# A change to a kernel

A Trainium2 kernel in Tile for eight cores. Each change is traced through the code before it is run; then its result is given, and at the end why.

## The inputs

From the reference program:

~~~python
kernel_name = 'mk_conv_seq_d2_conv_nchw128_168794'
~~~

The reference program's inputs, by name, type and shape, before any split over the cores:

~~~text
x: bfloat16 [4, 128, 64, 64]
L0_conv_g_w: bfloat16 [64, 128]
L0_conv_g_b: bfloat16 [64]
L0_conv_theta_w: bfloat16 [64, 128]
L0_conv_theta_b: bfloat16 [64]
L0_conv_phi_w: bfloat16 [64, 128]
L0_conv_phi_b: bfloat16 [64]
L0_conv_W_w: bfloat16 [128, 64]
L0_conv_W_b: bfloat16 [128]
L1_conv_Wq: bfloat16 [128, 128]
L1_conv_bq: bfloat16 [128]
L1_conv_Wk: bfloat16 [128, 128]
L1_conv_bk: bfloat16 [128]
L1_conv_Wv: bfloat16 [128, 128]
L1_conv_bv: bfloat16 [128]
~~~

## The kernel

This version passes the check below.

~~~python
import concourse.bass as bass
import concourse.tile as tile
from concourse import mybir
from concourse.libnrt import (
    TRN2_NUM_CORES_PER_NODE,
    PhysicalAddress,
    get_dma_mask_from_physical,
    logical_to_physical_core_id,
)
import numpy as np
import ml_dtypes
BF = mybir.dt.bfloat16
F32 = mybir.dt.float32
ALU = mybir.AluOpType
ACTF = mybir.ActivationFunctionType
ET = mybir.EngineType
NODE = TRN2_NUM_CORES_PER_NODE
def input_shard_spec():
    return {}
def _same_map():
    a = [logical_to_physical_core_id(l, 0, trn_type="TRN2") for l in range(NODE)]
    b = [logical_to_physical_core_id(l, 1, trn_type="TRN2") for l in range(NODE)]
    return a == b
def _peer(arm, rank):
    lg = arm.logical - arm.logical % 8 + rank
    ph = logical_to_physical_core_id(lg, arm.node_id_4 & 1, trn_type="TRN2")
    pa = PhysicalAddress.from_phys(ph)
    return pa.rid, pa.pnc, get_dma_mask_from_physical(arm.pa.phys, ph)
def kernel(tc: tile.TileContext, ins: dict, outs: list) -> None:
    nc = tc.nc
    from contextlib import ExitStack
    with ExitStack() as st:
        _body(tc, nc, ins, outs[0], st)
def _body(tc, nc, ins, out, st):
    cst = st.enter_context(tc.sbuf_pool(name="cst", bufs=1))
    ppool = st.enter_context(tc.sbuf_pool(name="pp", bufs=6))
    wk = st.enter_context(tc.sbuf_pool(name="wk", bufs=2))
    ps_pool = st.enter_context(tc.psum_pool(name="ps", bufs=3))
    acc_pool = st.enter_context(tc.psum_pool(name="acc", bufs=1))
    def T(shape, dt, name):
        return cst.tile(shape, dt, name=name)
    idt = nc.inline_tensor(np.eye(128, dtype=ml_dtypes.bfloat16), name="idt")
    ident = T([128, 128], BF, "ident")
    wnat = T([128, 3, 128], BF, "wnat")
    wn0 = T([64, 3, 128], BF, "wn0")
    wwn = T([128, 128], BF, "wwn")
    warm = T([128, 512], BF, "warm")
    nc.vector.memset(warm[:], 1.0)
    nc.gpsimd.dma_start(out=wn0[:, 0, :], in_=ins["L0_conv_theta_w"][:, :])
    nc.gpsimd.dma_start(out=wn0[:, 1, :], in_=ins["L0_conv_phi_w"][:, :])
    nc.scalar.dma_start(out=ident[:], in_=idt[:, :])
    pid = nc.sync.partition_id()
    xv = ins["x"].rearrange("b c (h y) w -> c b h (y w)", h=2)
    b_, h_ = pid // 2, pid % 2
    o_ = 1 - h_
    xo0 = T([128, 512], BF, "xo0")
    xoR = T([128, 3, 512], BF, "xoR")
    xtA = T([128, 4, 512], BF, "xtA")
    def ldx(dst, hh, a, n):
        nc.sync.dma_start(out=dst.rearrange("p (a b t) -> p a b t", a=1, b=1),
                          in_=xv[:, bass.ds(b_, 1), bass.ds(hh, 1), a:a + n])
    ldx(xo0[:], h_, 0, 512)
    ldx(xoR[:].rearrange("p a t -> p (a t)"), h_, 512, 1536)
    ldx(xtA[:].rearrange("p a t -> p (a t)"), o_, 0, 2048)
    xo = [xo0[:]] + [xoR[:, j, :] for j in range(3)]
    xs = xo + [xtA[:, j, :] for j in range(4)]
    thb = T([128, 1], BF, "thb")
    gb = T([128, 2], BF, "gb")
    wb = T([128, 1], BF, "wb")
    bq = T([128, 1], BF, "bq")
    bv = T([128, 1], BF, "bv")
    def col(name):
        return ins[name].rearrange("(p o) -> p o", o=1)
    nc.scalar.dma_start(out=thb[0:64, :], in_=col("L0_conv_theta_b"))
    nc.scalar.dma_start(out=thb[64:128, :], in_=col("L0_conv_theta_b"))
    nc.scalar.dma_start(out=wn0[:, 2, :], in_=ins["L0_conv_g_w"][:, :])
    g = [T([128, 4, 66], BF, f"g{j}") for j in range(8)]
    v = [T([128, 4, 130], BF, f"v{j}") for j in range(8)]
    for j in range(8):
        nc.gpsimd.memset(g[j][:, :, 64:66], 1.0)
    nc.gpsimd.memset(gb[:], 0.0)
    for j in range(8):
        nc.gpsimd.memset(v[j][:, :, 128:130], 1.0)
    nc.sync.dma_start(out=wwn[:, 0:64], in_=ins["L0_conv_W_w"][:, :])
    nc.sync.dma_start(out=wwn[:, 64:128], in_=ins["L0_conv_W_w"][:, :])
    nc.sync.dma_start(out=wnat[:, 0, :], in_=ins["L1_conv_Wq"][:, :])
    nc.sync.dma_start(out=wnat[:, 1, :], in_=ins["L1_conv_Wv"][:, :])
    nc.sync.dma_start(out=wnat[:, 2, :], in_=ins["L1_conv_Wk"][:, :])
    nc.sync.dma_start(out=gb[0:64, 0:1], in_=col("L0_conv_g_b"))
    nc.sync.dma_start(out=wb[:], in_=col("L0_conv_W_b"))
    nc.sync.dma_start(out=bq[:], in_=col("L1_conv_bq"))
    nc.sync.dma_start(out=bv[:], in_=col("L1_conv_bv"))
    ones = T([128, 2], BF, "ones")
    nc.vector.memset(ones[:], 1.0)
    NB = 8
    x1o = [T([128, 512], BF, f"x1o{j}") for j in range(4)]
    x1t = [T([128, 512], BF, f"x1t{j}") for j in range(4)]
    W8 = [256] * (NB - 1) + [260]
    rbuf = [T([128, 8, W8[j]], BF, f"rbuf{j}") for j in range(NB)]
    stat = rbuf[NB - 1][:, :, 256:260]
    for j in range(NB):
        nc.gpsimd.memset(rbuf[j][:].rearrange("p a t -> p (a t)").bitcast(F32), 0.0)
    nc.gpsimd.memset(stat, 1.0)
    coll = st.enter_context(
        tc.collective(
            replica_groups=[list(range(8))],
            shared_outs=[t[:] for t in x1t + rbuf + v[4:]],
            sems=8 + NB,
        )
    )
    arms = NODE if _same_map() else 4 * NODE
    def bits(m):
        return bin(m).count("1")
    def send_x1(j):
        for arm in tc.SwitchCoreId([ET.Pool], n=arms):
            rid, pnc, mask = _peer(arm, (arm.logical % 8) ^ 1)
            coll.remote_dma_fused([
                bass.RemoteDMATransfer(
                    dma_engine_mask=mask, srcs=[x1o[j][:]],
                    dsts=[bass.Dst(x1t[j][:], rid=rid, pnc=pnc, write_sem=coll.sems[j].sem)],
                ),
            ])
    def send_v(j):
        for arm in tc.SwitchCoreId([ET.Pool], n=arms):
            rid, pnc, mask = _peer(arm, (arm.logical % 8) ^ 1)
            coll.remote_dma_fused([
                bass.RemoteDMATransfer(
                    dma_engine_mask=mask, srcs=[v[j][:]],
                    dsts=[bass.Dst(v[4 + j][:], rid=rid, pnc=pnc, write_sem=coll.sems[4 + NB + j].sem)],
                ),
            ])
            coll.wait_inc(coll.sems[j], bits(mask), acquire=[x1t[j][:]])
            coll.wait_inc(coll.sems[4 + NB + j], bits(mask), acquire=[v[4 + j][:]])
    def send_out(j):
        for arm in tc.SwitchCoreId([ET.Pool], n=arms):
            r = arm.logical % 8
            if r:
                rid, pnc, mask = _peer(arm, 0)
                coll.remote_dma_fused([
                    bass.RemoteDMATransfer(
                        dma_engine_mask=mask, srcs=[rbuf[j][:, 0, :]],
                        dsts=[bass.Dst(rbuf[j][:, r, :], rid=rid, pnc=pnc, write_sem=coll.sems[4 + j].sem)],
                    )
                ])
            else:
                me = arm.pa.phys
                lg0 = arm.logical
                tot = 0
                for o in range(1, 8):
                    po = logical_to_physical_core_id(lg0 + o, arm.node_id_4 & 1, trn_type="TRN2")
                    tot += bits(get_dma_mask_from_physical(po, me))
                coll.wait_inc(coll.sems[4 + j], tot, acquire=[rbuf[j][:]])
    def PS(name):
        return ps_pool.tile([128, 1024], F32, name="ps", tag="ps")
    def AB(k):
        return acc_pool.tile([128, 512], F32, name=f"acc{k}", tag=f"acc{k}")
    wT = T([128, 3, 128], BF, "wT")
    wT1 = T([128, 2, 128], BF, "wT1")
    wwT = T([128, 2, 128], BF, "wwT")
    wbt = T([128, 1], F32, "wbt")
    ksc = T([128, 1], F32, "ksc")
    bqf = T([128, 1], F32, "bqf")
    thf = T([128, 1], F32, "thf")
    bvf = T([128, 1], F32, "bvf")
    def warmup(n, m=512):
        p = AB(0)
        for k in range(n):
            nc.tensor.matmul(p[:, 0:m], warm[:, 0:128], warm[:, 0:m], start=True, stop=True)
    def prep0():
        warmup(6)
        pw = [ps_pool.tile([128, 16, 128], BF, name="pw", tag="ps") for _ in range(2)]
        for k in range(2):
            for d in range(2):
                nc.tensor.transpose(pw[k][:, 0, d * 64:d * 64 + 64], wn0[:, k, :], ident[0:64, 0:64])
        nc.vector.tensor_copy(wT[:, 0, :], pw[0][:, 0, :])
        nc.scalar.copy(wT[:, 1, :], pw[1][:, 0, :])
        nc.vector.tensor_copy(thf[:], thb[:])
        warmup(3, 128)
    def prep_g():
        pg = acc_pool.tile([128, 8, 128], BF, name="pg", tag="acc0")
        nc.tensor.transpose(pg[:, 0, 0:64], wn0[:, 2, :], ident[0:64, 0:64])
        nc.vector.tensor_copy(wT[:, 2, 0:64], pg[:, 0, 0:64])
    def prep1():
        pw2 = ps_pool.tile([128, 16, 128], BF, name="pw2", tag="ps")
        for k in range(2):
            nc.tensor.transpose(pw2[:, k, :], wnat[:, k, :], ident[:])
        nc.tensor.transpose(pw2[:, 2, :], wwn[:], ident[:])
        nc.vector.memset(wwT[:], 0.0)
        nc.vector.tensor_copy(wT1[:], pw2[:, 0:2, :])
        nc.vector.tensor_copy(wwT[0:64, 0, :], pw2[0:64, 2, :])
        nc.vector.tensor_copy(wwT[64:128, 1, :], pw2[64:128, 2, :])
    def prep2():
        pw3 = PS("pw3")
        nc.tensor.matmul(pw3[:, 0:2], wwT[:, 0, :], gb[:], start=True, stop=False, skip_group_check=True)
        nc.tensor.matmul(pw3[:, 4:6], wnat[:, 2, :], ones[:], start=False, stop=True, skip_group_check=True)
        nc.vector.tensor_scalar(wbt[:], pw3[:, 0:1], wb[:], None, op0=ALU.add)
        nc.vector.tensor_scalar(ksc[:], pw3[:, 4:5], float(128.0 ** -0.5), None, op0=ALU.mult)
        nc.vector.tensor_copy(bqf[:], bq[:])
        nc.vector.tensor_copy(bvf[:], bv[:])
    th = [T([128, 512], BF, f"th{j}") for j in range(4)]
    ph = [T([128, 512], BF, f"ph{j}") for j in range(8)]
    q1 = [T([128, 512], BF, f"q1{j}") for j in range(4)]
    x1s = x1o + x1t
    def first():
        p0, p1, p2 = PS("p"), PS("p"), PS("p")
        nc.tensor.matmul(p0[:, 0:256], wT[:, 0, :], xo[0][:, 0:256], start=True, stop=True)
        nc.tensor.matmul(p1[:, 0:256], wT[:, 0, :], xo[0][:, 256:512], start=True, stop=True)
        nc.tensor.matmul(p2[:, 0:256], wT[:, 1, :], xo[0][:, 0:256], start=True, stop=True)
        pb = AB(1)
        nc.tensor.matmul(pb[:, 0:256], wT[:, 1, :], xo[0][:, 256:512], start=True, stop=True)
        nc.vector.tensor_scalar(th[0][:, 0:256], p0[:, 0:256], thb[:], None, op0=ALU.add)
        nc.scalar.activation(th[0][:, 256:512], p1[:, 0:256], ACTF.Identity, bias=thf[:])
        nc.scalar.copy(ph[0][:, 0:256], p2[:, 0:256])
        nc.vector.tensor_copy(ph[0][:, 256:512], pb[:, 0:256])
    def theta1():
        p = AB(1)
        nc.tensor.matmul(p[:], wT[:, 0, :], xo[1], start=True, stop=True)
        nc.vector.tensor_scalar(th[1][:], p[:], thb[:], None, op0=ALU.add)
    def phi1():
        p = AB(1)
        nc.tensor.matmul(p[:], wT[:, 1, :], xo[1], start=True, stop=True)
        nc.vector.tensor_copy(ph[1][:], p[:])
    def g_early(j):
        p = AB(j)
        for k in range(4):
            nc.tensor.matmul(p[:, 64 * k:64 * k + 64], xs[j][:, k * 128:(k + 1) * 128],
                             wT[:, 2, 0:64], start=(k == 0), stop=(k == 3), skip_group_check=True)
        nc.vector.tensor_copy(g[j][:, :, 0:64], p[:, 0:256].rearrange("p (k i) -> p k i", k=4))
    def proj_theta(j):
        p = PS("p")
        nc.tensor.matmul(p[:, 0:512], wT[:, 0, :], xo[j], start=True, stop=True)
        nc.vector.tensor_scalar(th[j][:], p[:, 0:512], thb[:], None, op0=ALU.add)
    def proj_kv(j, phi=True):
        p = PS("p")
        if phi:
            nc.tensor.matmul(p[:, 0:512], wT[:, 1, :], xs[j], start=True, stop=True)
        for k in range(4):
            nc.tensor.matmul(p[:, 512 + 64 * k:576 + 64 * k], xs[j][:, k * 128:(k + 1) * 128],
                             wT[:, 2, 0:64], start=(k == 0), stop=(k == 3), skip_group_check=True)
        if phi:
            nc.vector.tensor_copy(ph[j][:], p[:, 0:512])
        nc.vector.tensor_copy(g[j][:, :, 0:64], p[:, 512:768].rearrange("p (k i) -> p k i", k=4))
    G = []
    seg_first, seg_last, seg_kind, bank = set(), set(), {}, {}
    l0n = [0] * 4
    def A(n, qb):
        for _ in range(n):
            G.append(("0", qb, l0n[qb]))
            l0n[qb] += 1
    nseg = {}
    seg_no = [0]
    fin = [False]
    def B(qq, *chs, start=True, end=True):
        for k, ch in enumerate(chs):
            i = len(G)
            G.append(("1", qq, ch))
            if k == 0 and start:
                seg_first.add(i)
                seg_no[0] += 1
            bank[i] = seg_no[0] % 2 if fin[0] and qq > 3 or 3 in chs else 1
            if k == len(chs) - 1 and end:
                seg_last.add(i)
                seg_kind[i] = nseg.get(qq, 0)
                nseg[qq] = nseg.get(qq, 0) + 1
    for _ in range(4):
        A(2, 0); A(2, 1)
    A(8, 0); A(8, 1)
    A(2, 2); B(0, 0, 4); A(2, 2); B(1, 0, 4); A(2, 2); B(2, 0, 4, end=False); A(2, 2); B(2, 1, 5, start=False)
    A(2, 2); B(3, 0, 4, end=False); A(2, 2); B(3, 1, 5, start=False); A(4, 2)
    A(2, 3); B(0, 1, 5); A(2, 3); B(1, 1, 5); A(2, 3); B(4, 0, 4, end=False); A(2, 3); B(4, 1, 5, 2, 6, start=False)
    A(2, 3); B(5, 0, 4, 1, 5, end=False); A(2, 3); B(5, 2, 6, start=False); A(4, 3)
    fin[0] = True
    seg_no[0] = 1
    B(0, 2, 6); B(1, 2, 6); B(2, 2, 6); B(3, 2, 6); B(6, 0, 4, 1, 5, 2, 6, 3, 7)
    for qq in range(6):
        B(qq, 3, 7)
    B(7, 0, 4, 1, 5, 2, 6, 3, 7)
    NG = len(G)
    assert NG == 128 and l0n == [16] * 4
    cover = {}
    for k in G:
        assert k not in cover
        cover[k] = 1
    e0 = [G.index(("0", qb, 15)) for qb in range(4)]
    pst, pt, acc = {}, {}, {}
    part = {}
    done = set()
    def S(i):
        L, qb, c = G[i]
        p = PS("p")
        pst[i] = p
        if L == "0":
            ch, half = divmod(c, 2)
            for t in range(2):
                k = half * 2 + t
                lo = 64 * t
                nc.tensor.matmul(p[:, t * 512:(t + 1) * 512], ph[ch][lo:lo + 64, k * 128:(k + 1) * 128],
                                 th[qb][lo:lo + 64, :], start=True, stop=True)
        else:
            assert ("q", qb // 2) in done, (i, G[i])
            qs = q1[qb // 2][:, (qb % 2) * 256:(qb % 2) * 256 + 256]
            for k in range(4):
                nc.tensor.matmul(p[:, k * 256:(k + 1) * 256], x1s[c][:, k * 128:(k + 1) * 128], qs,
                                 start=(k % 2 == 0), stop=(k % 2 == 1), skip_group_check=True)
    def EXP(i):
        pt[i] = ppool.tile([128, 1024], BF, name="pt", tag="pt")
        nc.scalar.activation(pt[i][:], pst.pop(i)[:], ACTF.Exp)
    def PV(i):
        L, qb, c = G[i]
        p = pt.pop(i)
        if L == "0":
            if c == 0:
                acc["0", qb] = AB(1 if qb == 1 else 0)
            a = acc["0", qb]
            ch, half = divmod(c, 2)
            for t in range(2):
                k = half * 2 + t
                for s in range(4):
                    nc.tensor.matmul(a[:, s * 128:s * 128 + 65], p[:, t * 512 + s * 128:t * 512 + (s + 1) * 128],
                                     g[ch][:, k, 0:65], start=(c == 0 and t == 0 and s == 0),
                                     stop=(c == 15 and t == 1), skip_group_check=True)
        else:
            assert ("v", c) in done, (i, G[i])
            f, l = i in seg_first, i in seg_last
            split = qb == 7
            if f:
                acc["1", qb] = [AB(0), AB(1)] if split else [AB(bank[i])] * 2
            a = acc["1", qb]
            for k in range(4):
                for s in range(2):
                    o = a[s][:, 0:129] if split else a[s][:, s * 256:s * 256 + 129]
                    nc.tensor.matmul(o, p[:, k * 256 + s * 128:k * 256 + (s + 1) * 128],
                                     v[c][:, k, 0:129], start=(f and k == 0 and (s == 0 or split)),
                                     stop=(l and k == 3), skip_group_check=True)
            if l:
                seg_end(qb, seg_kind[i], nseg[qb])
    rstat = T([128, 32], F32, "rstat")
    ysb, yT = {}, {}
    def TB(qb, bf=False):
        k = 0 if qb in (0, 3) else 1
        return acc_pool.tile([128, 8, 128], BF, name="ptr", tag=f"acc{k}") if bf else AB(k)
    def l0_norm(qb):
        a = acc["0", qb][:].rearrange("p (s e) -> p s e", s=4)
        rc = rstat[:, 4 * qb:4 * qb + 4].unsqueeze(2)
        nc.vector.reciprocal(rc, a[:, :, 64:65])
        y = wk.tile([128, 4, 64], BF, name="y", tag="y")
        nc.vector.tensor_tensor(y[:], a[:, :, 0:64], rc.to_broadcast([128, 4, 64]), op=ALU.mult)
        ysb[qb] = y
    def l0_tr(qb):
        p = TB(qb, True)
        y = ysb.pop(qb)
        for s in range(2):
            nc.tensor.transpose(p[:, s, :], y[:, 2 * s:2 * s + 2, :].rearrange("p a i -> p (a i)"), ident[:])
        t = wk.tile([128, 2, 128], BF, name="yT", tag="yT")
        nc.vector.tensor_copy(t[:], p[:, 0:2, :])
        yT[qb] = t
    def l0_w(qb):
        p = TB(qb)
        t = yT.pop(qb)
        for s in range(4):
            nc.tensor.matmul(p[:, s * 128:(s + 1) * 128], wwT[:, s % 2, :], t[:, s // 2, :],
                             start=(s == 0), stop=(s == 3), skip_group_check=True)
        nc.vector.scalar_tensor_tensor(x1o[qb][:], p[:, 0:512], wbt[:], xo[qb], op0=ALU.add, op1=ALU.add)
        send_x1(qb)
    def l1_q(qb):
        p = TB(qb)
        nc.tensor.matmul(p[:, 0:512], wT1[:, 0, :], x1o[qb][:], start=True, stop=True)
        nc.vector.tensor_scalar(q1[qb][:], p[:, 0:512], bqf[:], ksc[:], op0=ALU.add, op1=ALU.mult)
        done.add(("q", qb))
    def l1_v(ch):
        p = TB(ch)
        for k in range(4):
            nc.tensor.matmul(p[:, 128 * k:128 * k + 128], x1s[ch][:, k * 128:(k + 1) * 128],
                             wT1[:, 1, :], start=(k == 0), stop=(k == 3), skip_group_check=True)
        nc.vector.tensor_copy(v[ch][:, :, 0:128], p[:, 0:512].rearrange("p (k i) -> p k i", k=4))
        send_v(ch)
        done.add(("v", ch))
        done.add(("v", ch + 4))
    osb = {}
    order = []
    def seg_end(qq, k, n):
        if qq == 7:
            o = wk.tile([128, 2, 128], BF, name="o", tag="o")
            a = acc["1", qq]
            rc = [wk.tile([128, 1], F32, name="rc", tag=f"rc{s}") for s in range(2)]
            for s in (1, 0):
                nc.vector.reciprocal(rc[s][:], a[s][:, 128:129])
            nc.scalar.activation(o[:, 1, :], a[1][:, 0:128], ACTF.Identity, scale=rc[1][:])
            nc.vector.tensor_scalar(o[:, 0, :], a[0][:, 0:128], rc[0][:], None, op0=ALU.mult)
            for s in range(2):
                nc.vector.tensor_copy(stat[:, 0, 1 + s:2 + s], a[s][:, 128:129])
            osb[qq] = o
            return
        a = acc["1", qq][0][:].rearrange("p (s e) -> p s e", s=2)[:, :, 0:129]
        if k < n - 1:
            if k == 0:
                part[qq] = T([128, 2, 129], F32, f"part{qq}")
                nc.vector.tensor_copy(part[qq][:], a)
            else:
                nc.vector.tensor_tensor(part[qq][:], a, part[qq][:], op=ALU.add)
            return
        o = wk.tile([128, 2, 128], BF, name="o", tag="o")
        if k:
            t = part[qq][:]
            nc.vector.tensor_tensor(t, a, t, op=ALU.add)
            a = t
        rc = rstat[:, 16 + 2 * qq:18 + 2 * qq].unsqueeze(2)
        nc.vector.reciprocal(rc, a[:, :, 128:129])
        nc.vector.tensor_tensor(o[:], a[:, :, 0:128], rc.to_broadcast([128, 2, 128]), op=ALU.mult)
        osb[qq] = o
        order.append(qq)
    ov = out.rearrange("b c (h q y) w -> q c b h (y w)", h=2, q=NB)
    def early_stat():
        c1 = wk.tile([128, 30], F32, name="c1", tag="c1")
        nc.vector.tensor_scalar(c1[:], rstat[:, 0:30], 1e-25, None, op0=ALU.is_ge)
        c2 = wk.tile([128, 30], F32, name="c2", tag="c2")
        nc.vector.scalar_tensor_tensor(c2[:], rstat[:, 0:30], 1e25, c1[:], op0=ALU.is_le, op1=ALU.mult)
        nc.vector.tensor_reduce(stat[:, 0, 0:1], c2[:], mybir.AxisListType.X, op=ALU.min)
    lastp = []
    def pre_last():
        for s in range(2):
            p = PS("p")
            nc.tensor.matmul(p[:, 0:128], ident[:], x1o[3][:, 256 + s * 128:384 + s * 128], start=True, stop=False)
            lastp.append(p)
    def l1_out(qq):
        if qq == 7:
            o = osb.pop(qq)
            for s in range(2):
                nc.tensor.matmul(lastp[s][:, 0:128], o[:, s, :], ident[:], start=False, stop=True)
            nc.vector.tensor_scalar(rbuf[qq][:, 0, 0:128], lastp[0][:, 0:128], bvf[:], None, op0=ALU.add)
            nc.scalar.activation(rbuf[qq][:, 0, 128:256], lastp[1][:, 0:128], ACTF.Identity, bias=bvf[:])
        else:
            p = ps_pool.tile([128, 16, 128], BF, name="ptr", tag="ps")
            o = osb.pop(qq)
            for s in range(2):
                nc.tensor.transpose(p[:, s, :], o[:, s, :], ident[:])
            nc.vector.scalar_tensor_tensor(rbuf[qq][:, 0, :], p[:, 0:2, :].rearrange("p s q -> p (s q)"), bv[:],
                                           x1o[qq // 2][:, (qq % 2) * 256:(qq % 2) * 256 + 256],
                                           op0=ALU.add, op1=ALU.add)
        send_out(qq)
        rv = rbuf[qq][:].rearrange("p (b h) t -> p h b t", b=4)
        for h in range(2):
            eng = nc.scalar if qq == 7 and h else nc.sync
            eng.dma_start(out=ov[qq][:, :, h, :], in_=rv[:, h, :, 0:256])
    tasks = {}
    def at(step, fn, *a):
        tasks.setdefault(step, []).append((fn, a))
    for c, step in ((2, 3), (3, 7), (4, 9), (5, 11), (6, 13), (7, 15)):
        at(step, proj_kv, c)
    at(17, prep1)
    at(19, prep2)
    at(21, proj_theta, 2)
    at(23, proj_theta, 3)
    for qb in range(4):
        e = e0[qb] + 1
        d = ((0, 2, 4, 6), (0, 1, 4, 8), (0, 1, 4, 8), (0, 1, 2, 3))[qb]
        at(e, l0_norm, qb)
        at(e + d[0], l0_tr, qb)
        at(e + d[1], l0_w, qb)
        at(e + d[2], l1_q, qb)
        at(e + d[3], l1_v, qb)
    LA = 2
    with tc.manual_schedule(engines={ET.PE, ET.Activation, ET.DVE}):
        prep0()
        first()
        ns = 0
        pend, pend2 = [], []
        for i in range(-LA, NG):
            while ns < NG and (ns <= i + LA or (ns <= i + LA + 1 and ns and G[ns][0] == "0" and G[ns][2] % 2)):
                S(ns)
                EXP(ns)
                ns += 1
            if i == -LA:
                prep_g()
                theta1()
                g_early(0)
            if i == 0:
                phi1()
            if i == 1:
                g_early(1)
            late = []
            for fn, a in tasks.pop(i, []):
                if fn is l0_norm:
                    fn(*a)
                else:
                    late.append((fn, a))
            if i == NG - 1:
                for qq in pend2 + pend:
                    l1_out(qq)
                pend2, pend = [], []
                early_stat()
                pre_last()
            if i >= 0:
                PV(i)
                for fn, a in late:
                    fn(*a)
                for qq in pend2:
                    l1_out(qq)
                pend2, pend = pend, list(order)
                order.clear()
        l1_out(7)
    assert not tasks and not order
    ok1 = T([128, 8, 3], F32, "ok1")
    ok2 = T([128, 8, 3], BF, "ok2")
    okn = T([1, 1], F32, "okn")
    flag = T([1, 1], mybir.dt.int32, "flag")
    nc.vector.tensor_scalar(ok1[:], stat[:, :, 0:3], 1e-25, None, op0=ALU.is_ge)
    nc.vector.scalar_tensor_tensor(ok2[:], stat[:, :, 0:3], 1e25, ok1[:], op0=ALU.is_le, op1=ALU.mult)
    pf = AB(1)
    nc.tensor.matmul(pf[0:1, 0:24], ones[:, 0:1], ok2[:].rearrange("p a t -> p (a t)"), start=True, stop=True)
    nc.vector.tensor_reduce(okn[:], pf[0:1, 0:24], mybir.AxisListType.X, op=ALU.add)
    nc.vector.tensor_scalar(flag[:], okn[:], 3071.5, None, op0=ALU.is_lt)
    bad = nc.values_load(flag[0:1, 0:1], min_val=0, max_val=1)
    with tc.If(bad > 0, preferred_fallthrough_block=False):
        _max_shifted(tc, nc, ins, out, ps_pool, acc_pool, dict(
            wT=wT, wT1=wT1, wwT=wwT, wbt=wbt, ksc=ksc, bqf=bqf, bvf=bvf, thf=thf, ident=ident, wn0=wn0))
def _max_shifted(tc, nc, ins, out, ps_pool, acc_pool, w):
    from contextlib import ExitStack
    with ExitStack() as st:
        pool = st.enter_context(tc.sbuf_pool(name="fb", bufs=1))
        def T(shape, dt, name):
            return pool.tile(shape, dt, name=name)
        x1d = nc.dram_tensor("x1_scratch", [128, 4096], BF)
        xf = ins["x"].rearrange("b c y w -> c b (y w)")
        of = out.rearrange("b c y w -> c b (y w)")
        fx = T([128, 4096], BF, "fx")
        fS = T([128, 4096], F32, "fS")
        fP = T([128, 4096], BF, "fP")
        fT = T([128, 8, 128], BF, "fT")
        ya = T([128, 128], F32, "ya")
        xq = T([128, 128], BF, "xq")
        q = T([128, 128], BF, "q")
        y = T([128, 128], BF, "y")
        zT = T([128, 128], BF, "zT")
        res = T([128, 128], BF, "res")
        mx = T([128, 1], F32, "mx")
        rs = T([128, 1], F32, "rs")
        ident = w["ident"][:]
        def PS():
            return ps_pool.tile([128, 1024], F32, name="ps", tag="ps")
        def PB():
            return ps_pool.tile([128, 16, 128], BF, name="ptr", tag="ps")
        def attend():
            for j in range(4):
                p = PS()
                for t in range(2):
                    c = j * 1024 + t * 512
                    nc.tensor.matmul(p[:, t * 512:(t + 1) * 512], q[:], fx[:, c:c + 512], start=True, stop=True)
                nc.scalar.copy(fS[:, j * 1024:(j + 1) * 1024], p[:])
            nc.vector.tensor_reduce(mx[:], fS[:], mybir.AxisListType.X, op=ALU.max)
            nc.vector.tensor_scalar(mx[:], mx[:], -1.0, None, op0=ALU.mult)
            nc.scalar.activation(fP[:], fS[:], ACTF.Exp, bias=mx[:], accum_out=rs[:])
            nc.vector.memset(ya[:], 0.0)
            with tc.For_i(0, 8) as j:
                p = PB()
                for k in range(4):
                    nc.tensor.transpose(p[:, k, :], fP[:, bass.ds(j * 512 + k * 128, 128)], ident)
                    nc.tensor.transpose(p[:, 4 + k, :], fx[:, bass.ds(j * 512 + k * 128, 128)], ident)
                nc.scalar.copy(fT[:], p[:, 0:8, :])
                a = acc_pool.tile([128, 512], F32, name="acc0", tag="acc0")
                for k in range(4):
                    nc.tensor.matmul(a[:, 0:128], fT[:, k, :], fT[:, 4 + k, :], start=(k == 0), stop=(k == 3))
                nc.vector.tensor_tensor(ya[:], a[:, 0:128], ya[:], op=ALU.add)
            nc.vector.reciprocal(rs[:], rs[:])
            nc.vector.tensor_scalar(y[:], ya[:], rs[:], None, op0=ALU.mult)
            p = PB()
            nc.tensor.transpose(p[:, 0, :], y[:], ident)
            nc.scalar.copy(zT[:], p[:, 0, :])
        with tc.For_i(0, 4) as b:
            nc.sync.dma_start(out=fx[:].rearrange("p (a t) -> p a t", a=1), in_=xf[:, bass.ds(b, 1), :])
            with tc.For_i(0, 32) as t:
                nc.sync.dma_start(out=xq[:].rearrange("p (a t) -> p a t", a=1),
                                  in_=xf[:, bass.ds(b, 1), bass.ds(t * 128, 128)])
                p = PS()
                nc.tensor.matmul(p[:, 0:128], w["wT"][:, 0, :], xq[:], start=True, stop=True)
                nc.vector.tensor_scalar(y[:], p[:, 0:128], w["thf"][:], None, op0=ALU.add)
                p = PS()
                nc.tensor.matmul(p[:, 0:128], w["wn0"][:, 1, :], y[0:64, :], start=True, stop=True)
                nc.vector.tensor_copy(q[:], p[:, 0:128])
                attend()
                p = PS()
                nc.tensor.matmul(p[0:64, 0:128], w["wT"][:, 2, 0:64], zT[:], start=True, stop=True)
                nc.scalar.copy(y[0:64, :], p[0:64, 0:128])
                p = PS()
                nc.tensor.matmul(p[:, 0:128], w["wwT"][0:64, 0, :], y[0:64, :], start=True, stop=True)
                nc.vector.scalar_tensor_tensor(res[:], p[:, 0:128], w["wbt"][:], xq[:], op0=ALU.add, op1=ALU.add)
                nc.sync.dma_start(out=x1d[:, bass.ds(t * 128, 128)], in_=res[:])
            nc.sync.dma_start(out=fx[:], in_=x1d[:, :])
            with tc.For_i(0, 32) as t:
                nc.sync.dma_start(out=xq[:], in_=x1d[:, bass.ds(t * 128, 128)])
                p = PS()
                nc.tensor.matmul(p[:, 0:128], w["wT1"][:, 0, :], xq[:], start=True, stop=True)
                nc.vector.tensor_scalar(q[:], p[:, 0:128], w["bqf"][:], w["ksc"][:], op0=ALU.add, op1=ALU.mult)
                attend()
                p = PS()
                nc.tensor.matmul(p[:, 0:128], w["wT1"][:, 1, :], zT[:], start=True, stop=True)
                nc.vector.scalar_tensor_tensor(res[:], p[:, 0:128], w["bvf"][:], xq[:], op0=ALU.add, op1=ALU.add)
                nc.sync.dma_start(out=of[:, bass.ds(b, 1), bass.ds(t * 128, 128)],
                                  in_=res[:].rearrange("p (a t) -> p a t", a=1))
~~~

## The check

Each version is built for the chip and then run in the instruction-level simulator with its race detector on. The run must end, and the outputs must be finite and agree with the reference within bounds. A version can fail by a data race, a semaphore race, a deadlock, NaN or inf, wrong values, a read of memory that it has not written, or a refusal by the build. The simulator fills memory that was never written with NaN and refuses most reads of bytes that still belong to an earlier tile. Tile gives a tile its slot at its first write; tiles of one tag take their slots in the order in which the code first writes them, while other ready work may be reordered; a deadlock over slots is found when the kernel is built. The race detector takes semaphore waits and drains, with what follows from them, as order. Queue order serves between TensorE's matmuls and transposes, except in the row-tile case below; on another engine it does not order a compute instruction's write after an earlier compute instruction's read, whatever the distance. It also counts as data races, when nothing orders them, two engines on one PSUM bank and 32-partition quadrant, reads included; two matmuls from different row tiles of one tiling mode into one bank and quadrant; and two Pool instructions in which different Q7 cores both read or both write the same 16 partitions, the cores being counted from each operand's start partition. A wait on an engine's compute instruction covers its earlier compute instructions. Most reads of SBUF or PSUM bytes last written under another tensor's name are refused, padding included.

## Change 1, to the kernel above

~~~diff
--- before.py
+++ after.py
@@ -265,8 +265,8 @@
     for _ in range(4):
         A(2, 0); A(2, 1)
     A(8, 0); A(8, 1)
-    A(2, 2); B(0, 0, 4); A(2, 2); B(1, 0, 4); A(2, 2); B(2, 0, 4, end=False); A(2, 2); B(2, 1, 5, start=False)
-    A(2, 2); B(3, 0, 4, end=False); A(2, 2); B(3, 1, 5, start=False); A(4, 2)
+    A(4, 2); B(0, 0, 4); A(2, 2); B(1, 0, 4); A(2, 2); B(2, 0, 4, end=False); A(2, 2); B(2, 1, 5, start=False)
+    A(2, 2); B(3, 0, 4, end=False); A(2, 2); B(3, 1, 5, start=False); A(2, 2)
     A(2, 3); B(0, 1, 5); A(2, 3); B(1, 1, 5); A(2, 3); B(4, 0, 4, end=False); A(2, 3); B(4, 1, 5, 2, 6, start=False)
     A(2, 3); B(5, 0, 4, 1, 5, end=False); A(2, 3); B(5, 2, 6, start=False); A(4, 3)
     fin[0] = True
@@ -453,7 +453,7 @@
     at(23, proj_theta, 3)
     for qb in range(4):
         e = e0[qb] + 1
-        d = ((0, 2, 4, 6), (0, 1, 4, 8), (0, 1, 4, 8), (0, 1, 2, 3))[qb]
+        d = ((0, 2, 4, 6), (1, 2, 3, 6), (0, 1, 4, 8), (0, 1, 2, 3))[qb]
         at(e, l0_norm, qb)
         at(e + d[0], l0_tr, qb)
         at(e + d[1], l0_w, qb)
~~~

### Trace

1. Hunks.
 - Hunk 1, first line: `A(2, 2); B(0, 0, 4)` becomes `A(4, 2); B(0, 0, 4)`, shifting every level-1 entry of that stretch by two places in `G`.
 - Hunk 1, second line: the closing `A(4, 2)` becomes `A(2, 2)`.
 - Hunk 2: the offsets for qb 1 go from (0, 1, 4, 8) to (1, 2, 3, 6), moving `l0_tr`, `l0_w`, `l1_q` and `l1_v` of qb 1. These use tag `acc1`, `y`, `yT`, `x1o[1]`, `q1[1]`, `v[1]`, and the `send_x1(1)`/`send_v(1)` semaphores.

2. Counts for hunk 1. The prefix is 16 + 16 = 32 entries, with `e0[0]` = 23 and `e0[1]` = 31. The qb 2 entries are now 4 + 2·6 = 16; before, 2·6 + 4 = 16. `assert NG == 128 and l0n == [16] * 4` holds. `cover` sees the same set of entries, so no duplicate appears.

3. New positions: A 32–35, B0 36–37, A 38–39, B1 40–41, A 42–43, B2 44–45, A 46–47, B2 48–49, A 50–51, B3 52–53, A 54–55, B3 56–57, A 58–59. `e0[2]` stays 59, so everything from 60 on is unchanged, qb 2's and qb 3's tasks included.

4. Hunk 2 steps, with e = 32: norm 32, tr 33, w 34, q 35, v 38. For qb 0, e = 24: norm 24, tr 24, w 26, q 28, v 30. All keys are popped before step 127, so `assert not tasks` is met.

5. Does a task borrow `acc1` in the middle of an open accumulation? `TB(1)` gives `acc1`, and the early segments have `bank` 1 (`fin[0]` false, no 3 in `chs`). The order of first writes on `acc1` is:
 - qb 1's sums, ending with PV(31);
 - `l0_tr` after PV(33), `l0_w` after PV(34), `l1_q` after PV(35);
 - segment B0 over 36–37, closed by `seg_end` after PV(37);
 - `l1_v(1)` after PV(38);
 - B1 40–41, B2 44–49, B3 52–57;
 - `l0_tr(2)` at 60.

 No task falls inside 44–49 or 52–57. The old step for `l1_v(1)`, 40, would now meet B1's open segment; the new 38 falls between B0 and B1.

6. Is qb 1's sum still read in time? `l0_norm(1)` runs at 32 before PV(32), and its reciprocal and multiply are the last readers of the old `acc1` tile. PV(32) opens qb 2 on `acc0`, whose last borrower is `l1_v(0)` at 30. The tile at 33 follows the norm, so the slot is released by earlier instructions.

7. Are operands ready for the level-1 scores? S(36) runs at i = 34; `("q", 0)` was added at 28. S(37) reads `x1s[4]` = `x1t[0]`, acquired by `send_v(0)` at 30. S(44) runs at i = 42; `("q", 1)` came at 35. S(49) runs at i = 47 and needs `x1t[1]`, acquired by `send_v(1)` at 38. Every read follows its acquire.

8. The `("v", c)` assertions: PV(36) and PV(37) use channels 0 and 4, done at 30. PV(48) and PV(49) use 1 and 5, done at 38. Later uses of 5 are at 57 and beyond. Satisfied.

9. Lookahead and slots. At i = 30, S(32) and S(33) go out; i = 31 none, since G[34] has c = 2; i = 32 gives 34 and 35; i = 34 gives 36; i = 35 gives 37; i = 36 gives 38 and 39. At most four `pt` tiles are live against `bufs=6`. Each `ps` tile is drained by the EXP issued right after its S. Three `ps` slots suffice.

10. Could the tighter chain 33, 34, 35, 36 deadlock? PE at `l0_w` waits for the DVE copy to `yT`, at `l1_q` for `x1o[1]`, and at PV(36) for the DVE read into `q1[1]`. Each DVE instruction precedes its waiter in the written order and depends only on earlier matmuls. That leaves stalls, not a cycle.

11. Pool and the peer core. `send_x1(1)` moves from 33 to 34 and `send_v(1)` from 40 to 38, still x1 before v. Semaphores are `coll.sems[1]` and `coll.sems[13]`, one use each, with the same `bits(mask)`. Each core sends before it waits, in the two lines preceding `coll.wait_inc(coll.sems[j], ...)`.

12. Partial sums: B0's first segment still copies `part[0]` at 37 before `l1_v(1)` rewrites `acc1`; segment order per qq is unchanged, so `seg_kind` and `nseg` are too. `y` and `yT` have two slots, with qb 0's long consumed.

13. Weighing: the riskiest place is `l1_v(1)` on `acc1` between two segments. Step 38 lies after `seg_last` at 37 and before PV(40), which closes it. No fault was found; the forecast is a pass.

Verdict before the run: it passes the check (chance of passing: 94 in 100).

### Result

The version passed the check.

## Why change 1 passed

A near version deadlocked:

~~~text
concourse.bass_interp.DeadlockException: Deadlock detected!
Tile acc1_3459 (needed by I-3460, InstMatmult from kernel.py::367) is waiting for a slot of tag 'acc1' (without tag= or offset=, a tile's tag is its name) of pool 'acc' (bufs=1); all of that tag's slots are held by acc1_3450.
If the tiles on a line above must be live at the same time, raise bufs= for their tag or give some of them another tag.
Core 0, ins I-3461, InstTensorScalarPtr from kernel.py::368 deadlocked waiting for instruction I-3460, InstMatmult from kernel.py::367 to complete in instruction I-3461
[cut]
~~~

From that version to this one:

~~~diff
--- before.py
+++ after.py
@@ -454,5 +454,5 @@
     for qb in range(4):
         e = e0[qb] + 1
-        d = ((0, 2, 4, 6), (0, 1, 4, 8), (0, 1, 4, 8), (0, 1, 2, 3))[qb]
+        d = ((0, 2, 4, 6), (1, 2, 3, 6), (0, 1, 4, 8), (0, 1, 2, 3))[qb]
         at(e, l0_norm, qb)
         at(e + d[0], l0_tr, qb)
~~~

All of qb 1's tail tasks after `l0_norm` borrow tag `acc1`, which has one slot (`bufs=1`), through `TB(1)`. The early level-1 segments use the same tag. Under `manual_schedule`, PE keeps the written order, so a task must not ask for `acc1` between a segment's first PV and its last.

The first hunk puts segment B0 at entries 36–37, B1 at 40–41 and B2 at 44–49. With e = 32, the new offsets `(1, 2, 3, 6)` put `l1_q(1)` after PV(35) and `l1_v(1)` after PV(38), both outside any open segment.

The near version keeps `(0, 1, 4, 8)`, which puts `l1_q(1)` after PV(36). B0's tile is then open, and PV(37), which closes it, stands later in PE's order. The message fits: a matmul waits for the slot of `acc1` held by `acc1_3450` (B0's tile: the numbers from 3451 to 3458 fit the eight matmuls of PV(36)), and a tensor-scalar instruction waits for that matmul, the pair that `l1_q` writes. Had that been passed, `l1_v(1)` at 40 would have met B1 open (not run).

The rule comes from the message and the check: a deadlock over slots is found when the kernel is built. That a tile takes its slot at its first write is stated there too.

On a chip. No chip run of this version is shown, and a pass in the simulator leaves that open.

The trace in hindsight. The forecast was right. Step 5 decided it, by placing every qb 1 task between segments on `acc1`. It names only old step 40 as a clash; the near version's message points earlier, to `l1_q(1)` at 36 (lines 367 and 368, counted from the diff's line numbers, are its matmul and `tensor_scalar`), which the trace never listed.

Step 10 is false in "depends only on earlier matmuls": the DVE instruction after `l0_w` also reads `wbt` and the DMA-loaded `xo[1]`, and that after `l1_q` reads `bqf` and `ksc`. No cycle follows.

Step 11 is false in "sends before it waits, in the two lines preceding": the x1 send is in `send_x1`, at 34, and `coll.wait_inc` only declares a count that later accesses to the acquired buffers wait for.

The result settles the deadlock question of step 10.

To carry over. When entries of an interleaved schedule move under a manual order, recheck each deferred task that borrows a single-slot PSUM tag: its step must fall outside the first and last PV of every segment open on that tag.
